# A change to a kernel

A Trainium2 kernel in raw Bass. Each change is traced through the code before it is run; then its result is given, and at the end why.

## The inputs

From the reference program:

~~~python
kernel_name = 'mk_prb_d1_jaxref_r8_12c2d6'
~~~

The reference program's inputs, by name, type and shape:

~~~text
L0_attn_hidden_states: float32 [4, 512, 512]
L0_attn_Wq: float32 [4096, 512]
L0_attn_Wk: float32 [1024, 512]
L0_attn_Wv: float32 [1024, 512]
L0_attn_Wo: float32 [512, 4096]
L0_attn_Wg: float32 [4096, 512]
L0_attn_Win: float32 [32, 512]
L0_attn_dt_bias: float32 [32]
L0_attn_A_log_bias: float32 [32]
L0_attn_gnorm_w: float32 [128]
L0_ffn_router_w: float32 [512, 16]
L0_ffn_router_b: float32 [16]
L0_ffn_router_bias: float32 [16]
L0_ffn_ew1: float32 [16, 512, 128]
L0_ffn_eb1: float32 [16, 128]
L0_ffn_ew2: float32 [16, 512, 128]
L0_ffn_eb2: float32 [16, 128]
L0_ffn_ew3: float32 [16, 128, 512]
L0_ffn_eb3: float32 [16, 512]
L0_ffn_sw1: float32 [512, 256]
L0_ffn_sb1: float32 [256]
L0_ffn_sw2: float32 [512, 256]
L0_ffn_sb2: float32 [256]
L0_ffn_sw3: float32 [256, 512]
L0_ffn_sb3: float32 [512]
~~~

## The kernel

This version passes the check below. Parts that the changes do not touch are left out, as marked.

~~~python
from contextlib import ExitStack
import numpy as np
import concourse.bass as bass
from concourse import mybir
F32 = mybir.dt.float32
F32R = mybir.dt.float32r
ALU = mybir.AluOpType
ACT = mybir.ActivationFunctionType
AX = mybir.AxisListType
P = 128
HID = 512
KC = HID // P
H, KV, D = 32, 8, 128
HG = H // KV
B, L = 4, 512
NCH = L // P
HALVES = 2
ROWS = B // HALVES
NT = ROWS * NCH
TOK = NT * P
E, GROUPS = 16, 4
EG = E // GROUPS
SLICES = E + 2
RMS_EPS = 1e-5
LN_EPS = 1e-5
MASKED = -1e30
LW = H + E
STEPS = KV * ROWS
ATT_PIECES = 6 + 14 * KV
FFN_PIECES = 4 * (SLICES + 1)
HALF_PIECES = ATT_PIECES + FFN_PIECES
PW = 3 * 512 // 4
BLOCKS = ROWS * SLICES
CONSTS = 16
CONST_DMAS = 9
def build(nc, x, wq, wg, wkv, wo, wlog, dtb, alog, gnw, rb, rbias, w123, b1, b2, b3, cos, sin, gdram, out):
    ctx = ExitStack()
    with ctx:
        def sb(name, shape, dt=F32):
            return ctx.enter_context(nc.sbuf_tensor(name, shape, dt))
        def pb(name):
            return ctx.enter_context(nc.psum_tensor(name, [P, 512], F32))
# ... lines 43 to 45 left out
        coef = sb("coef", [P, 4, NT, H])
# ... lines 47 to 55 left out
        wgh = sb("wgh", [P, KC, 512], F32R)
        wgl = sb("wgl", [P, KC, 512], F32R)
        woh = sb("woh", [P, HG, 512], F32R)
        wol = sb("wol", [P, HG, 512], F32R)
# ... lines 60 to 62 left out
        qh = sb("qh", [P, HG, 512], F32R)
# ... lines 64 to 68 left out
        vh = sb("vh", [P, 512], F32R)
        vl = sb("vl", [P, 512], F32R)
        vf = sb("vf", [P, 512])
# ... lines 72 to 74 left out
        gate = sb("gate", [P, HG, 512])
# ... lines 76 to 94 left out
        before = sb("before", [P, E, E])
# ... lines 96 to 99 left out
        gn = sb("gn", [P, 1])
# ... lines 101 to 118 left out
        def small(i):
            o = NT * LW + i * NH8
            return gflat[:, o:o + NH8].rearrange("p (t n) -> p t n", t=NT)
# ... lines 122 to 127 left out
        def route(o, n):
            return rflat[:, KC * LW + o:KC * LW + o + NT * n].rearrange("p (t n) -> p t n", t=NT)
# ... lines 130 to 134 left out
        PJ = [pb("PJ0"), pb("PJ1")]
        SC, TR, YI, YE, CS, OU = [pb(n) for n in ("SC", "TR", "YI", "YE", "CS", "OU")]
        STEP_N = {}
        def step_sem(name, n):
            s_ = ctx.enter_context(nc.semaphore(name))
            STEP_N[name] = (s_, n)
            return s_
        def sem(name):
            return ctx.enter_context(nc.semaphore(name))
# ... lines 144 to 150 left out
        LAGGED = {"oproj", "rsln", "rms", "zhi", "z", "accd", "zlo"}
        S = {k: sem("s_" + k) for k in per_step}
# ... lines 153 to 198 left out
        def value(name, s, half, k):
            n = per_step[name]
            if name in LAGGED:
                s = s + half
            return n * (s + 1) + k
        class At:
            def __init__(self, eng, s, half):
                self.eng, self.s, self.half = eng, s, half
            def wait(self, name, k):
                self.put(S[name], value(name, self.s, self.half, k))
            def before(self, name, k):
                self.put(S[name], value(name, self.s, self.half, k - per_step[name]))
            def put(self, semaphore, count):
                if self.eng is nc.sync:
                    hold(self.eng, semaphore, count)
                else:
                    self.eng.wait_ge(semaphore, count)
        def piece_base(half):
            return half * HALF_PIECES
        NPH = 3
        def hold(eng, semaphore, count):
            eng.wait_ge(semaphore, count)
            eng.sem_inc(passed, 1)
        def end_phase(eng, half, k):
            eng.drain().then_inc(phase, 1)
            hold(eng, phase, half * (4 * NPH) + 4 * (k + 2))
        def wkvflat(t, j):
            return t[:, 2 * j:2 * j + 2, :].rearrange("p a b -> p (a b)")
        HH, HL = [vwh, sth], [vwl, stl]
        FW = [(wqfh, wqfl), (wgfh, wgfl)]
        def z_lo(pool, at, c):
            at.wait("zhi", c + 1)
            nc.gpsimd.tensor_tensor(zl[:], yb[:, c, :], zh[:].bitcast(F32), ALU.subtract).then_inc(S["zlo"], 1)
        block = ctx.enter_context(nc.Block())
        @block.sync
        def _(sp):
# ... lines 235 to 247 left out
            def piece(half, n, src):
                hold(sp, wsplit_lo, piece_base(half) + n[0] + 1)
                sp.dma_start(stage[:, n[1], 0:src.shape[-1]], src).then_inc(stg[n[1]], 16)
            with sp.Fori(0, HALVES) as half:
# ... lines 252 to 270 left out
                with sp.Fori(0, KV) as kv:
                    kvn = (kv + 1) % KV
                    for b in range(ROWS):
                        s = half * STEPS + kv * ROWS + b
                        at = At(sp, s, half)
                        def gload(c):
                            if c < 2:
                                at.before("expg", c + 2)
                                at.before("gmask", c + 3)
                            elif c == 2:
                                at.wait("gmask", 1)
                            else:
                                at.wait("expg", 1)
                                at.wait("gmask", 2)
                            src = gdram[bass.ds(half, 1), bass.ds(kv * HG, HG), b * NCH + c, :]
                            src = src.rearrange("o h i -> (o h) i").partition_broadcast(P)
                            sp.dma_start(gbc[:, c % 2, :].rearrange("p (h i) -> p h i", h=HG), src).then_inc(
                                gb_in[c % 2], 16)
                        def att_piece(j, src):
                            piece(half, (6 + kv * 14 + j, j % 2), src)
                        def row(w, k, j):
                            return w[bass.ds(k, 1), j].rearrange("o p n -> (o p) n")
# ... lines 293 to 302 left out
                            gload(3)
                        else:
                            gload(0)
                            gload(1)
                            att_piece(6, row(wo, kv, 2))
                            att_piece(7, row(wo, kv, 3))
                            gload(2)
                            att_piece(8, row(wkv, kvn, 0))
                            att_piece(9, row(wkv, kvn, 1))
                            att_piece(10, row(wq, kvn, 0))
                            att_piece(11, row(wq, kvn, 1))
                            gload(3)
                            att_piece(12, row(wq, kvn, 2))
                            att_piece(13, row(wq, kvn, 3))
                def ffn_pieces(e, n0):
                    for i in range(4):
                        piece(half, (ATT_PIECES + n0 + i, i % 2),
                              w123[bass.ds(e, 1), :, i * PW:(i + 1) * PW].rearrange("o p n -> (o p) n"))
                ffn_pieces(0, 0)
                with sp.Fori(0, SLICES // 2) as ep:
                    for j in range(2):
# ... lines 324 to 330 left out
        def _(pool):
            g = nc.gpsimd
            made = [0]
            def link(ins):
                made[0] += 1
                ins.then_inc(const_made, 1)
                pool.wait_ge(const_made, made[0])
            for t, v in ((ones, 1.0), (ident, 0.0), (upper, 1.0), (amask, 0.0), (before, 1.0), (lneps, LN_EPS),
                         (rmseps, RMS_EPS), (one, 1.0), (gate18, 1.0), (rs, 1.0)):
# ... lines 340 to 350 left out
            def split_lo(half, n, hi_out, lo_out):
                pool.wait_ge(wsplit_hi, piece_base(half) + n[0] + 1)
                g.tensor_tensor(lo_out, stage[:, n[1], 0:lo_out.shape[-1]], hi_out.bitcast(F32), ALU.subtract).then_inc(wsplit_lo, 1)
            with pool.Fori(0, HALVES) as half:
                for j in range(2):
# ... lines 356 to 359 left out
                with pool.Fori(0, KV) as kv:
                    for b in range(ROWS):
                        s = half * STEPS + kv * ROWS + b
                        at = At(pool, s, half)
                        def w_lo(j, hi_out, lo_out):
                            split_lo(half, (6 + kv * 14 + j, j % 2), hi_out, lo_out)
                        def gmasked(c):
                            pool.wait_ge(gb_in[c % 2], (s * 2 + c // 2 + 1) * 16)
                            if c < 2:
                                at.before("wlo", c + 3)
                            else:
                                at.wait("wlo", c - 1)
                            g.tensor_tensor(gm[:, c % 2, :].rearrange("p (h i) -> p h i", h=HG),
                                            gbc[:, c % 2, :].rearrange("p (h i) -> p h i", h=HG),
                                            amask[:].unsqueeze(1).broadcast_to([P, HG, P]),
                                            ALU.add).then_inc(S["gmask"], 1)
                        def rope_lo(i, hi, lo):
                            at.wait("ropehi", i + 1)
                            g.tensor_tensor(lo, t2[:, (5 * b + i) % 2, :], hi.bitcast(F32),
                                            ALU.subtract).then_inc(S["ropelo"], 1)
                        gmasked(0)
                        gmasked(1)
                        rope_lo(0, kh[:], kl[:])
                        for j in range(4):
                            if j == 1:
                                at.wait("vhi", 1)
                                g.tensor_tensor(vl[:], vf[:], vh[:].bitcast(F32), ALU.subtract).then_inc(S["vlo"], 1)
                            rope_lo(j + 1, qh[:, j, :], ql[:, j, :])
                            if b == 0:
                                w_lo(j, wgh[:, j, :], wgl[:, j, :])
                            else:
                                w_lo(4 + j, woh[:, j, :], wol[:, j, :])
                        for c in range(NCH):
                            z_lo(pool, at, c)
                            if c < 2:
                                gmasked(c + 2)
                            if b == 1 and c < 3:
                                for j in (2 * c, 2 * c + 1):
                                    if j < 2:
                                        w_lo(8 + j, wkvflat(wkvh, j), wkvflat(wkvl, j))
                                    else:
                                        w_lo(8 + j, wqh[:, j - 2, :], wql[:, j - 2, :])
                at = At(pool, half * STEPS + STEPS, half)
                for c in range(NCH):
                    z_lo(pool, at, c)
                end_phase(pool, half, 1)
                def ffn_lo(j, n0):
                    for i in range(4):
                        o = slice(i * PW, (i + 1) * PW)
                        split_lo(half, (ATT_PIECES + n0 + i, i % 2), FW[j][0][:, o], FW[j][1][:, o])
                ffn_lo(0, 0)
                with pool.Fori(0, SLICES // 2) as ep:
                    for j in range(2):
                        for blk in range(2):
                            f = half * BLOCKS + ep * 4 + 2 * j + blk
                            pool.wait_ge(f_hi, f + 1)
                            g.tensor_tensor(HL[blk][:], gm[:, blk, :], HH[blk][:].bitcast(F32),
                                            ALU.subtract).then_inc(f_lo, 1)
                            if blk == 0:
                                ffn_lo(1 - j, ep * 8 + 4 * j + 4)
                end_phase(pool, half, 2)
        @block.scalar
        def _(act):
            a = nc.scalar
            def split_hi(half, n, hi_out, scale=None):
                act.wait_ge(stg[n[1]], ((piece_base(half) + n[0] - n[1]) // 2 + 1) * 16)
                if scale is not None:
                    src = stage[:, n[1], 0:hi_out.shape[-1]]
                    a.activation(src, src, ACT.Copy, scale=scale[0]).then_inc(wscaled, 1)
                    act.wait_ge(wscaled, scale[1])
                a.activation(hi_out, stage[:, n[1], 0:hi_out.shape[-1]], ACT.Copy).then_inc(wsplit_hi, 1)
            act.wait_ge(const_in, 16 * CONST_DMAS)
            act.wait_ge(const_made, CONSTS)
            a.activation(gn[:], gn[:], ACT.Copy, scale=0.5).then_inc(aseq, 1)
            a.activation(b1t[:], b1t[:], ACT.Copy, scale=0.5).then_inc(aseq, 1)
            a.activation(nA[:], nA[:], ACT.Exp).then_inc(aseq, 1)
            act.wait_ge(aseq, 3)
            with act.Fori(0, HALVES) as half:
# ... lines 438 to 451 left out
                act.wait_ge(to_act, half * 4 + 2)
                a.activation(ee, ee, ACT.Exp, scale=-1.0).then_inc(to_dve, 1)
                act.wait_ge(to_act, half * 4 + 3)
                a.activation(ll, uu, ACT.Ln).then_inc(to_dve, 1)
# ... lines 456 to 458 left out
                end_phase(act, half, 0)
                def rms_batch(at, half):
                    at.before("ssqc", 4)
                    a.activation(rs[:], rs[:], ACT.Ln, scale=1.0 / D, bias=rmseps[:, 0:1]).then_inc(S["rsln"], 1)
                    at.wait("rsln", 1)
                    a.activation(rs[:], rs[:], ACT.Exp, scale=-0.5).then_inc(S["rms"], 1)
                def z_hi(at, c):
                    at.wait("z", c + 1)
                    if c == 0:
                        at.before("oproj", 4)
                    else:
                        at.wait("oproj", c)
                    a.activation(zh[:], yb[:, c, :], ACT.Copy).then_inc(S["zhi"], 1)
                with act.Fori(0, KV) as kv:
                    for b in range(ROWS):
                        s = half * STEPS + kv * ROWS + b
                        at = At(act, s, half)
                        def w_hi(j, hi_out, scale=None):
                            split_hi(half, (6 + kv * 14 + j, j % 2), hi_out, scale)
                        def head(kind, c, h):
                            return hcoef[:, b, kind, c, h:h + 1]
                        def rope_hi(i, hi):
                            at.wait("rope", i + 1)
                            a.activation(hi, t2[:, (5 * b + i) % 2, :], ACT.Copy).then_inc(S["ropehi"], 1)
                        def decay(c):
                            at.wait("gmask", c + 1)
                            for h in range(HG):
                                gv = gm[:, c % 2, h * P:(h + 1) * P]
                                ins = a.activation(gv, gv, ACT.Exp, bias=head(0, c, h))
                            ins.then_inc(S["dec"], 1)
                        def exp_g(c):
                            at.wait("zlo", c + 1)
                            a.activation(yb[:, c, :], gbc[:, c % 2, :], ACT.Exp).then_inc(S["expg"], 1)
                        def vw_hi(c):
                            if c:
                                at.wait("cstate", c)
                            for h in range(HG):
                                ins = a.activation(vwh[:, h * P:(h + 1) * P], vf[:, c * P:(c + 1) * P], ACT.Copy,
                                                   scale=head(2, c, h))
                            ins.then_inc(S["vwhi"], 1)
                        at.wait("proj", 2)
                        a.activation(y2[:], PJ[1][:], ACT.Copy).then_inc(S["vraw"], 1)
                        rope_hi(0, kh[:])
                        rope_hi(1, qh[:, 0, :])
                        at.wait("tr", 1)
                        a.activation(vf[:], TR[:], ACT.Copy)
                        a.activation(vh[:], TR[:], ACT.Copy).then_inc(S["vhi"], 1)
                        rms_batch(at, half)
                        at.wait("tr", 2)
                        a.activation(knh[:], TR[:, 0:3 * P].rearrange("p (a b) -> p a b", a=3),
                                     ACT.Copy).then_inc(S["knhi"], 1)
                        for j in range(1, 4):
                            rope_hi(j + 1, qh[:, j, :])
                            for i in ((0, 1) if j == 1 else (j,)):
                                if b == 0:
                                    w_hi(i, wgh[:, i, :])
                                else:
                                    w_hi(4 + i, woh[:, i, :], (gn[:, 0:1], (half * KV + kv) * HG + i + 1))
                        at.wait("coef", 1)
                        decay(0)
                        vw_hi(0)
                        z_hi(at, 0)
                        for c in range(NCH):
                            if c:
                                z_hi(at, c)
                            at.wait("wsc", c + 1)
                            if c:
                                at.wait("yintra", c)
                            a.activation(wfh[:], gm[:, c % 2, :], ACT.Copy).then_inc(S["whi"], 1)
                            at.wait("proj", 7 + c)
                            at.before("u", 4)
                            a.activation(gate[:, c, :], PJ[c % 2][:], ACT.Tanh, scale=0.5).then_inc(S["tanh"], 1)
                            if c:
                                exp_g(c)
                            if c < 3:
                                at.wait("stt", c + 1)
                                if c:
                                    at.wait("yinter", c)
                                a.activation(sth[:], st[:], ACT.Copy).then_inc(S["sthi"], 1)
                                decay(c + 1)
                                if c < 2:
                                    vw_hi(c + 1)
                                if b == 1:
                                    for j in (2 * c, 2 * c + 1):
                                        w_hi(8 + j, wkvflat(wkvh, j) if j < 2 else wqh[:, j - 2, :])
                            if c:
                                at.wait("ssq", c)
                                a.activation(rs[:, c - 1, :], TR[:], ACT.Copy).then_inc(S["ssqc"], 1)
                            at.wait("y", c + 1)
                            a.activation(y2[:], yb[:, c, :], ACT.Square).then_inc(S["ysq"], 1)
                        at.wait("ssq", 4)
                        a.activation(rs[:, 3, :], TR[:], ACT.Copy).then_inc(S["ssqc"], 1)
                at = At(act, half * STEPS + STEPS, half)
                rms_batch(at, half)
                for c in range(NCH):
                    z_hi(at, c)
                end_phase(act, half, 1)
                def ffn_hi(j, n0):
                    for i in range(4):
                        split_hi(half, (ATT_PIECES + n0 + i, i % 2), FW[j][0][:, i * PW:(i + 1) * PW])
                ffn_hi(0, 0)
                with act.Fori(0, SLICES // 2) as ep:
                    for j in range(2):
                        for blk in range(2):
# ... lines 563 to 568 left out
                            a.activation(t2[:, blk, :], up[:], ACT.Identity, scale=0.5, bias=bias)
                            a.activation(gm[:, blk, :], up[:], ACT.Tanh, scale=0.5, bias=bias).then_inc(f_act, 1)
                            act.wait_ge(f_mul, f + 3)
                            act.wait_ge(f_down, (f + half) * 4 + 4)
# ... lines 573 to 578 left out
        def _(pe):
            def mm3(out_, a_hi, a_lo, b_hi, b_lo, first, last):
                nc.tensor.matmul(out_, a_hi, b_hi, start=first, stop=False)
                nc.tensor.matmul(out_, a_hi, b_lo, start=False, stop=False)
                return nc.tensor.matmul(out_, a_lo, b_hi, start=False, stop=last)
            pe.wait_ge(const_made, CONSTS)
            pe.wait_ge(const_in, 16 * CONST_DMAS)
            with pe.Fori(0, HALVES) as half:
# ... lines 587 to 612 left out
                for t in range(NT):
# ... lines 614 to 617 left out
                    if t:
                        pe.wait_ge(b3_added, half * NT + t)
                    nc.tensor.matmul(PJ[0][:], gateT, b3t, start=True, stop=True).then_inc(b3_done, 1)
                end_phase(pe, half, 0)
                def out_proj(at, c, row):
                    at.wait("zlo", c + 1)
                    if c == 0:
                        at.before("accd", 4)
                    else:
                        at.wait("accd", c)
                    for h in range(HG):
                        hs = slice(h * P, (h + 1) * P)
                        ins = mm3(OU[:], zh[:, hs], zl[:, hs], woh[:, h, :], wol[:, h, :], h == 0, h == HG - 1)
                    ins.then_inc(S["oproj"], 1)
                with pe.Fori(0, KV) as kv:
                    for b in range(ROWS):
                        s = half * STEPS + kv * ROWS + b
                        at = At(pe, s, half)
                        rows = slice(b * L, (b + 1) * L)
                        def weights(n):
                            pe.wait_ge(wsplit_lo, piece_base(half) + kv * 14 + 6 + n + 2)
                        def project(bank, wh_, wl_):
                            for k in range(KC):
                                ins = mm3(PJ[bank][:], wh_[k], wl_[k], xnh[:, k, rows], xnl[:, k, rows], k == 0,
                                          k == KC - 1)
                            ins.then_inc(S["proj"], 1)
                        def proj_q(j):
                            hs = slice(j * P, (j + 1) * P)
                            project(j % 2, [wqh[:, k, hs] for k in range(KC)], [wql[:, k, hs] for k in range(KC)])
                        def proj_g(j):
                            hs = slice(j * P, (j + 1) * P)
                            project(j % 2, [wgh[:, k, hs] for k in range(KC)], [wgl[:, k, hs] for k in range(KC)])
                        def scores(c):
                            if c == 0:
                                at.before("wsc", 4)
                            else:
                                at.wait("wsc", c)
                            cs = slice(c * P, (c + 1) * P)
                            mm3(SC[:].rearrange("p (h i) -> p h i", h=HG), kh[:, cs], kl[:, cs], qh[:, :, cs],
                                ql[:, :, cs], True, True).then_inc(S["score"], 1)
                        def chunk_state(c):
                            at.wait("vwlo", c + 1)
                            if c == 0:
                                at.before("stt", 3)
                            else:
                                at.wait("stt", c)
                            mm3(CS[:], knh[:, c, :], knl[:, c, :], vwh[:], vwl[:], True, True).then_inc(S["cstate"], 1)
                        def inter(c):
                            at.wait("stlo", c)
                            if c == 1:
                                at.before("yt", 3)
                            else:
                                at.wait("yt", c - 1)
                            cs = slice(c * P, (c + 1) * P)
                            for h in range(HG):
                                hs = slice(h * P, (h + 1) * P)
                                ins = mm3(YE[:, hs], sth[:, hs], stl[:, hs], qh[:, h, cs], ql[:, h, cs], True, True)
                            ins.then_inc(S["yinter"], 1)
                        def intra(c):
                            at.wait("wlo", c + 1)
                            if c == 0:
                                at.wait("vlo", 1)
                                at.before("y", 4)
                            else:
                                at.wait("y", c)
                            cs = slice(c * P, (c + 1) * P)
                            mm3(YI[:], vh[:, cs], vl[:, cs], wfh[:], wfl[:], True, True).then_inc(S["yintra"], 1)
                        def squares(c):
                            at.wait("ysq", c + 1)
                            if c:
                                at.wait("ssqc", c)
                            nc.tensor.matmul(TR[:], ones[:], y2[:], start=True, stop=True).then_inc(S["ssq"], 1)
# ... lines 690 to 695 left out
                        if b == 0:
                            weights(0)
                        at.wait("roperd", 1)
                        proj_q(0)
                        at.wait("vraw", 1)
# ... lines 701 to 705 left out
                        at.wait("rope", 1)
                        at.wait("vhi", 1)
                        for i in range(3):
                            ins = nc.tensor.transpose(TR[:, i * P:(i + 1) * P], t2[:, (5 * b) % 2, i * P:(i + 1) * P],
                                                      ident[:])
                        ins.then_inc(S["tr"], 1)
                        for j in (2, 3):
                            at.wait("roperd", j)
                            proj_q(j)
                        at.wait("knlo", 1)
                        at.wait("knhi", 1)
                        at.wait("ropelo", 5)
                        scores(0)
                        for c in range(NCH):
                            if b == 0:
                                weights(4)
                            if c < 2:
                                at.wait("roperd", 4 + c)
                            else:
                                at.wait("gated", c - 1)
                            proj_g(c)
                            if c < 3:
                                chunk_state(c)
                            if c:
                                inter(c)
                            if c < 3:
                                scores(c + 1)
                            intra(c)
                            if c:
                                squares(c - 1)
                            if b == 1:
                                weights(8)
                            out_proj(at, c, 1 - b)
                        squares(3)
                at = At(pe, half * STEPS + STEPS, half)
                for c in range(NCH):
                    out_proj(at, c, 1)
                end_phase(pe, half, 1)
                def down(f, blk, j):
                    pe.wait_ge(f_lo, f + 2)
                    for t, bank in enumerate((SC, YI, YE, OU)):
                        ts = slice(t * P, (t + 1) * P)
                        pe.wait_ge(f_acc, (f + half) * 4 + t + 1)
                        mm3(bank[:], HH[blk][:, ts], HL[blk][:, ts], FW[j][0][:, 1024:1536], FW[j][1][:, 1024:1536],
                            True, True).then_inc(f_down, 1)
# ... lines 751 to 767 left out
        def _(dve):
            v = nc.vector
            PRO = 64
            dve.wait_ge(const_made, CONSTS)
            dve.wait_ge(const_in, 16 * CONST_DMAS)
            with dve.Fori(0, HALVES) as half:
                n = [0]
                def link(ins):
                    n[0] += 1
                    ins.then_inc(dseq, 1)
                    dve.wait_ge(dseq, half * PRO + n[0])
# ... lines 779 to 789 left out
                def normalise(t):
                    if t >= 2:
                        dve.wait_ge(xt_tr, half * NT + t - 1)
                    v.tensor_scalar(t2[:, t % 2, :], acc[:, t, :], mv[:, t, 0:1], rstd[:, t:t + 1], ALU.subtract,
                                    ALU.mult).then_inc(xt_made, 1)
                normalise(0)
                for t in range(NT):
# ... lines 797 to 800 left out
                    v.tensor_tensor(xnl[:, :, ts], PJ[t % 2][:].rearrange("p (k n) -> p k n", k=KC),
                                    xnh[:, :, ts].bitcast(F32), ALU.subtract).then_inc(xt_lo, 1)
                    if t == 0:
                        dve.wait_ge(wl_hi, half + 1)
                        v.tensor_tensor(wll, wlraw, wlh.bitcast(F32), ALU.subtract).then_inc(wl_lo, 1)
                def bc(ap, shape, axis):
                    return ap.unsqueeze(axis).broadcast_to(shape)
# ... lines 808 to 811 left out
                link(v.tensor_reduce(mx1[:, :, 0], lgr, AX.X, ALU.max))
                v.tensor_tensor(sm, lgr, mx1.broadcast_to([P, NT, E]), ALU.subtract).then_inc(to_act, 1)
                link(v.tensor_tensor(zz, lg[:, :, 0:H], bc(dtbb[:], [P, NT, H], 1), ALU.add))
                link(v.tensor_scalar(dd, zz, -1.0, None, ALU.mult))
                v.tensor_tensor(ee, zz, dd, ALU.max).then_inc(to_act, 1)
                dve.wait_ge(to_dve, half * 5 + 2)
                link(v.tensor_scalar(uu, ee, 1.0, None, ALU.add))
                v.tensor_scalar(dd, uu, 1.0, None, ALU.subtract).then_inc(to_act, 1)
                dve.wait_ge(to_dve, half * 5 + 3)
                link(v.tensor_scalar(gg, dd, 0.0, None, ALU.is_equal))
# ... lines 822 to 827 left out
                link(v.tensor_tensor(gg, dt, bc(nA[:], [P, NT, H], 1), ALU.mult))
                v.tensor_scalar(gg, gg, -1.0, None, ALU.mult).then_inc(g_made, 1)
                dve.wait_ge(cums, half + 1)
                link(v.tensor_copy(gcum, SC[:, 0:NH8]))
                gc3 = gcum.rearrange("p (t n) -> p t n", t=NT)
                last3 = YI[:, 0:NH8].rearrange("p (t n) -> p t n", t=NT)
                v.tensor_scalar(negG, gc3, -1.0, None, ALU.mult).then_inc(gcum_made, 1)
                v.tensor_tensor(wdec, last3, gc3, ALU.subtract)
                v.tensor_copy(cdec, last3).then_inc(to_act, 1)
# ... lines 837 to 844 left out
                def ranks(out_, vals, m, t0, nt):
                    w = nt * m * m
                    gt = yflat[:, 0:w].rearrange("p (t a b) -> p t a b", t=nt, a=m)
                    eq = yflat[:, 1024:1024 + w].rearrange("p (t a b) -> p t a b", t=nt, a=m)
                    vt = vals[:, t0:t0 + nt, :]
                    shape = [P, nt, m, m]
                    link(v.tensor_tensor(gt, bc(vt, shape, 2), bc(vt, shape, 3), ALU.is_gt))
                    link(v.tensor_tensor(eq, bc(vt, shape, 2), bc(vt, shape, 3), ALU.is_equal))
                    link(v.tensor_tensor(eq, eq, bc(before[:, 0:m, 0:m], shape, 1), ALU.mult))
                    link(v.tensor_tensor(gt, gt, eq, ALU.add))
                    link(v.tensor_reduce(out_[:, t0:t0 + nt, :], gt, AX.X, ALU.add))
# ... lines 856 to 863 left out
                ranks(rk, mk, E, 4, 4)
                v.scalar_tensor_tensor(gate18[:, :, 1:E + 1], rk, 2.0, sc_, ALU.is_lt, ALU.mult).then_inc(gate_made, 1)
                dve.wait_ge(to_dve, half * 5 + 5)
                v.tensor_tensor(wdec, wdec, dt, ALU.mult)
                for t in range(NT):
# ... lines 869 to 872 left out
                    dve.wait_ge(b3_done, half * NT + t + 1)
                    v.tensor_tensor(acc[:, t, :], acc[:, t, :], PJ[0][:], ALU.add).then_inc(b3_added, 1)
                v.memset(yb[:], 0.0)
                v.memset(rs[:], 1.0)
                assert n[0] <= PRO
                dve.sem_inc(dseq, PRO - n[0])
                end_phase(dve, half, 0)
                def late_z(at, c):
                    at.wait("rms", 1)
                    at.before("u", c + 1)
                    v.tensor_tensor(yb[:, c, :], yb[:, c, :], rs[:, c, :], ALU.mult).then_inc(S["z"], 1)
                def late_acc(at, c, row):
                    at.wait("oproj", c + 1)
                    tile = acc[:, row * NCH + c, :]
                    v.tensor_tensor(tile, tile, OU[:], ALU.add).then_inc(S["accd"], 1)
                with dve.Fori(0, KV) as kv:
                    for b in range(ROWS):
                        s = half * STEPS + kv * ROWS + b
                        at = At(dve, s, half)
                        def head(kind, c, h):
                            return hcoef[:, b, kind, c, h:h + 1]
                        def rope(i, bank):
                            slot = (5 * b + i) % 2
                            at.wait("proj", (1, 3, 4, 5, 6)[i])
                            if i < 2:
                                at.before("ropelo", 4 + i)
                            else:
                                at.wait("ropelo", i - 1)
                            if i == 2:
                                at.wait("tr", 2)
                            if i:
                                at.wait("rope", i)
                            else:
                                at.before("rope", 5)
                            hd = D // 2
                            v.tensor_tensor(t1[:], PJ[bank][:], cosb[:], ALU.mult)
                            v.tensor_tensor(t2[0:hd, slot, :], PJ[bank][hd:D, :], sinb[0:hd, :], ALU.mult)
                            v.tensor_tensor(t2[hd:D, slot, :], PJ[bank][0:hd, :], sinb[hd:D, :],
                                            ALU.mult).then_inc(S["roperd"], 1)
                            at.wait("roperd", i + 1)
                            v.tensor_tensor(t2[:, slot, :], t1[:], t2[:, slot, :], ALU.add).then_inc(S["rope"], 1)
                        def weigh(c):
                            at.wait("score", c + 1)
                            at.wait("dec", c + 1)
                            for h in range(HG):
                                hs = slice(h * P, (h + 1) * P)
                                ins = v.scalar_tensor_tensor(gm[:, c % 2, hs], SC[:, hs], head(1, c, h),
                                                             gm[:, c % 2, hs], ALU.mult, ALU.mult)
                            ins.then_inc(S["wsc"], 1)
                        def vw_lo(c):
                            at.wait("vwhi", c + 1)
                            for h in range(HG):
                                hs = slice(h * P, (h + 1) * P)
                                ins = v.scalar_tensor_tensor(vwl[:, hs], vf[:, c * P:(c + 1) * P], head(2, c, h),
                                                             vwh[:, hs].bitcast(F32), ALU.mult, ALU.subtract)
                            ins.then_inc(S["vwlo"], 1)
                        v.tensor_copy(hcoef[:, b], coef[:, :, b * NCH:(b + 1) * NCH, bass.ds(kv * HG, HG)]).then_inc(
                            S["coef"], 1)
                        at.wait("coef", 1)
                        rope(0, 0)
                        rope(1, 0)
                        rope(2, 1)
                        at.wait("knhi", 1)
                        v.tensor_tensor(knl[:], TR[:, 0:3 * P].rearrange("p (a b) -> p a b", a=3),
                                        knh[:].bitcast(F32), ALU.subtract).then_inc(S["knlo"], 1)
                        rope(3, 0)
                        rope(4, 1)
                        late_z(at, 0)
                        vw_lo(0)
                        weigh(0)
                        for c in range(NCH):
                            at.wait("whi", c + 1)
                            v.tensor_tensor(wfl[:], gm[:, c % 2, :], wfh[:].bitcast(F32),
                                            ALU.subtract).then_inc(S["wlo"], 1)
                            at.wait("tanh", c + 1)
                            v.scalar_tensor_tensor(gate[:, c, :], gate[:, c, :], 1.0, PJ[c % 2][:], ALU.add,
                                                   ALU.mult).then_inc(S["gated"], 1)
                            if c < 3:
                                at.wait("cstate", c + 1)
                                if c == 0:
                                    v.tensor_copy(st[:], CS[:]).then_inc(S["stt"], 1)
                                else:
                                    at.wait("sthi", c)
                                    at.wait("stt", c)
                                    for h in range(HG):
                                        hs = slice(h * P, (h + 1) * P)
                                        ins = v.scalar_tensor_tensor(st[:, hs], st[:, hs], head(3, c, h),
                                                                     CS[:, hs], ALU.mult, ALU.add)
                                    ins.then_inc(S["stt"], 1)
                            if c:
                                at.wait("yinter", c)
                                at.wait("expg", c)
                                v.tensor_tensor(yb[:, c, :], YE[:], yb[:, c, :], ALU.mult).then_inc(S["yt"], 1)
                            if c < 3:
                                at.wait("sthi", c + 1)
                                v.tensor_tensor(stl[:], st[:], sth[:].bitcast(F32), ALU.subtract).then_inc(
                                    S["stlo"], 1)
                                weigh(c + 1)
                                if c < 2:
                                    vw_lo(c + 1)
                            at.wait("yintra", c + 1)
                            if c:
                                at.wait("yt", c)
                                v.tensor_tensor(yb[:, c, :], YI[:], yb[:, c, :], ALU.add).then_inc(S["y"], 1)
                            else:
                                at.wait("zlo", 1)
                                v.tensor_copy(yb[:, 0, :], YI[:]).then_inc(S["y"], 1)
                            if c < 3:
                                late_z(at, c + 1)
                            late_acc(at, c, 1 - b)
                        for c in range(NCH):
                            at.wait("ysq", c + 1)
                            if c == 0:
                                at.wait("gated", 4)
                            yv = yb[:, c, :].rearrange("p (h i) -> p h i", h=HG)
                            v.tensor_tensor(yv, yv, gate[:, :, c * P:(c + 1) * P], ALU.mult).then_inc(S["u"], 1)
                at = At(dve, half * STEPS + STEPS, half)
                for c in range(NCH):
                    late_z(at, c)
# ... lines 992 to 994 left out
                def add_down(f, blk, col):
                    for t, bank in enumerate((SC, YI, YE, OU)):
                        dve.wait_ge(f_down, (f + half) * 4 + t + 5)
                        tile = acc[:, blk * NCH + t, :]
                        v.scalar_tensor_tensor(tile, bank[:], gate18[:, blk * NCH + t, bass.ds(col, 1)], tile,
                                               ALU.mult, ALU.add).then_inc(f_acc, 1)
                with dve.Fori(0, SLICES // 2) as ep:
                    v.tensor_copy(fb1[:], b1t[:, bass.ds(ep * 2, 2)]).then_inc(f_bias, 1)
                    for j in range(2):
                        for blk in range(2):
# ... lines 1005 to 1007 left out
                            dve.wait_ge(f_act, f + 1)
                            v.scalar_tensor_tensor(gv, gv, 1.0, t2[:, blk, :], ALU.add, ALU.mult).then_inc(f_silu, 1)
                            dve.wait_ge(f_silu, f + 1)
                            v.scalar_tensor_tensor(gv, [PJ[1], CS][blk][:], b2t[:, bass.ds(e, 1)], gv, ALU.add,
                                                   ALU.mult).then_inc(f_mul, 1)
                            add_down(f, 1 - blk, e + 1 if blk else e)
                add_down((half + 1) * BLOCKS, 1, SLICES)
                end_phase(dve, half, 2)
_OUT = (HALVES, NT, P, HID)
def kernel(**inputs):
# ... lines 1018 to 1022 left out
    def by_group(w, n):
        return w.reshape(KV, n, KC, P).transpose(0, 2, 3, 1)
# ... lines 1025 to 1027 left out
    def up(we, ws):
        w = np.concatenate([we, ws.reshape(HID, 2, P).transpose(1, 0, 2)])
        return w.reshape(SLICES, KC, P, P).transpose(0, 2, 1, 3).reshape(SLICES, P, HID)
# ... lines 1031 to 1049 left out
    for name, w in arrays.items():
        w = np.ascontiguousarray(w)
        feed[f"in_{name}"] = w
        args[name] = nc.dram_tensor(f"in_{name}", w.shape, mybir.dt.from_np(w.dtype), kind="ExternalInput").ap()
    args["gdram"] = nc.dram_tensor("decay_exponents", (HALVES, H, NT, P), F32, kind="Internal").ap()
    args["out"] = nc.dram_tensor("out", _OUT, F32, kind="ExternalOutput").ap()
# ... lines 1056 to 1059 left out
~~~

## The check

Each version is built for the chip and then run in the instruction-level simulator with its race detector on. The run must end, and the outputs must be finite and agree with the reference within bounds. A version can fail by a data race, a semaphore race, a deadlock, NaN or inf, wrong values, a read of memory that it has not written, or a refusal by the build. The simulator fills memory that was never written with NaN and refuses most reads of bytes that still belong to an earlier tile.

## Change 1, to the kernel above

~~~diff
--- before.py
+++ after.py
@@ -309,9 +309,9 @@
                             gload(2)
                             att_piece(8, row(wkv, kvn, 0))
                             att_piece(9, row(wkv, kvn, 1))
+                            gload(3)
                             att_piece(10, row(wq, kvn, 0))
                             att_piece(11, row(wq, kvn, 1))
-                            gload(3)
                             att_piece(12, row(wq, kvn, 2))
                             att_piece(13, row(wq, kvn, 3))
                 def ffn_pieces(e, n0):
@@ -378,27 +378,30 @@
                             g.tensor_tensor(lo, t2[:, (5 * b + i) % 2, :], hi.bitcast(F32),
                                             ALU.subtract).then_inc(S["ropelo"], 1)
                         gmasked(0)
-                        gmasked(1)
                         rope_lo(0, kh[:], kl[:])
+                        z_lo(pool, at, 0)
+                        at.wait("vhi", 1)
+                        g.tensor_tensor(vl[:], vf[:], vh[:].bitcast(F32), ALU.subtract).then_inc(S["vlo"], 1)
                         for j in range(4):
-                            if j == 1:
-                                at.wait("vhi", 1)
-                                g.tensor_tensor(vl[:], vf[:], vh[:].bitcast(F32), ALU.subtract).then_inc(S["vlo"], 1)
                             rope_lo(j + 1, qh[:, j, :], ql[:, j, :])
-                            if b == 0:
-                                w_lo(j, wgh[:, j, :], wgl[:, j, :])
-                            else:
-                                w_lo(4 + j, woh[:, j, :], wol[:, j, :])
-                        for c in range(NCH):
-                            z_lo(pool, at, c)
-                            if c < 2:
-                                gmasked(c + 2)
-                            if b == 1 and c < 3:
+                            if j == 0:
+                                gmasked(1)
+                            else:
+                                for i in ((0, 1), (2, 3), ())[j - 1]:
+                                    if b == 0:
+                                        w_lo(i, wgh[:, i, :], wgl[:, i, :])
+                                    else:
+                                        w_lo(4 + i, woh[:, i, :], wol[:, i, :])
+                        for c in range(NCH - 1):
+                            z_lo(pool, at, c + 1)
+                            if b == 1:
                                 for j in (2 * c, 2 * c + 1):
                                     if j < 2:
                                         w_lo(8 + j, wkvflat(wkvh, j), wkvflat(wkvl, j))
                                     else:
                                         w_lo(8 + j, wqh[:, j - 2, :], wql[:, j - 2, :])
+                            if c < 2:
+                                gmasked(c + 2)
                 at = At(pool, half * STEPS + STEPS, half)
                 for c in range(NCH):
                     z_lo(pool, at, c)
@@ -492,55 +495,64 @@
                         def vw_hi(c):
                             if c:
                                 at.wait("cstate", c)
+                            else:
+                                at.wait("vhi", 1)
                             for h in range(HG):
                                 ins = a.activation(vwh[:, h * P:(h + 1) * P], vf[:, c * P:(c + 1) * P], ACT.Copy,
                                                    scale=head(2, c, h))
                             ins.then_inc(S["vwhi"], 1)
+                        def weight_hi(i):
+                            if b == 0:
+                                w_hi(i, wgh[:, i, :])
+                            else:
+                                w_hi(4 + i, woh[:, i, :], (gn[:, 0:1], (half * KV + kv) * HG + i + 1))
+                        def silu_gate(c):
+                            at.wait("proj", 7 + c)
+                            if c == 0:
+                                at.before("u", 4)
+                            a.activation(gate[:, c, :], PJ[c % 2][:], ACT.Tanh, scale=0.5).then_inc(S["tanh"], 1)
+                        rms_batch(at, half)
                         at.wait("proj", 2)
                         a.activation(y2[:], PJ[1][:], ACT.Copy).then_inc(S["vraw"], 1)
                         rope_hi(0, kh[:])
-                        rope_hi(1, qh[:, 0, :])
+                        z_hi(at, 0)
                         at.wait("tr", 1)
                         a.activation(vf[:], TR[:], ACT.Copy)
                         a.activation(vh[:], TR[:], ACT.Copy).then_inc(S["vhi"], 1)
-                        rms_batch(at, half)
+                        rope_hi(1, qh[:, 0, :])
+                        at.wait("coef", 1)
+                        vw_hi(0)
                         at.wait("tr", 2)
                         a.activation(knh[:], TR[:, 0:3 * P].rearrange("p (a b) -> p a b", a=3),
                                      ACT.Copy).then_inc(S["knhi"], 1)
-                        for j in range(1, 4):
-                            rope_hi(j + 1, qh[:, j, :])
-                            for i in ((0, 1) if j == 1 else (j,)):
-                                if b == 0:
-                                    w_hi(i, wgh[:, i, :])
-                                else:
-                                    w_hi(4 + i, woh[:, i, :], (gn[:, 0:1], (half * KV + kv) * HG + i + 1))
-                        at.wait("coef", 1)
+                        rope_hi(2, qh[:, 1, :])
+                        weight_hi(0)
+                        weight_hi(1)
                         decay(0)
-                        vw_hi(0)
-                        z_hi(at, 0)
+                        rope_hi(3, qh[:, 2, :])
+                        weight_hi(2)
+                        weight_hi(3)
+                        rope_hi(4, qh[:, 3, :])
+                        silu_gate(0)
                         for c in range(NCH):
-                            if c:
-                                z_hi(at, c)
                             at.wait("wsc", c + 1)
                             if c:
                                 at.wait("yintra", c)
                             a.activation(wfh[:], gm[:, c % 2, :], ACT.Copy).then_inc(S["whi"], 1)
-                            at.wait("proj", 7 + c)
-                            at.before("u", 4)
-                            a.activation(gate[:, c, :], PJ[c % 2][:], ACT.Tanh, scale=0.5).then_inc(S["tanh"], 1)
-                            if c:
-                                exp_g(c)
                             if c < 3:
+                                z_hi(at, c + 1)
                                 at.wait("stt", c + 1)
                                 if c:
                                     at.wait("yinter", c)
                                 a.activation(sth[:], st[:], ACT.Copy).then_inc(S["sthi"], 1)
-                                decay(c + 1)
-                                if c < 2:
-                                    vw_hi(c + 1)
                                 if b == 1:
                                     for j in (2 * c, 2 * c + 1):
                                         w_hi(8 + j, wkvflat(wkvh, j) if j < 2 else wqh[:, j - 2, :])
+                                if c < 2:
+                                    vw_hi(c + 1)
+                                decay(c + 1)
+                                silu_gate(c + 1)
+                                exp_g(c + 1)
                             if c:
                                 at.wait("ssq", c)
                                 a.activation(rs[:, c - 1, :], TR[:], ACT.Copy).then_inc(S["ssqc"], 1)
@@ -712,30 +724,36 @@
                         for j in (2, 3):
                             at.wait("roperd", j)
                             proj_q(j)
+                        if b == 0:
+                            out_proj(at, 0, 1 - b)
+                            weights(4)
+                        at.wait("roperd", 4)
+                        proj_g(0)
+                        if b == 1:
+                            weights(8)
+                            out_proj(at, 0, 1 - b)
                         at.wait("knlo", 1)
                         at.wait("knhi", 1)
                         at.wait("ropelo", 5)
                         scores(0)
                         for c in range(NCH):
-                            if b == 0:
-                                weights(4)
-                            if c < 2:
-                                at.wait("roperd", 4 + c)
-                            else:
-                                at.wait("gated", c - 1)
-                            proj_g(c)
                             if c < 3:
                                 chunk_state(c)
                             if c:
                                 inter(c)
                             if c < 3:
+                                if c == 0:
+                                    at.wait("roperd", 5)
+                                else:
+                                    at.wait("gated", c)
+                                proj_g(c + 1)
+                            intra(c)
+                            if c < 3:
                                 scores(c + 1)
-                            intra(c)
                             if c:
                                 squares(c - 1)
-                            if b == 1:
-                                weights(8)
-                            out_proj(at, c, 1 - b)
+                            if c < 3:
+                                out_proj(at, c + 1, 1 - b)
                         squares(3)
                 at = At(pe, half * STEPS + STEPS, half)
                 for c in range(NCH):
@@ -929,24 +947,29 @@
                         v.tensor_copy(hcoef[:, b], coef[:, :, b * NCH:(b + 1) * NCH, bass.ds(kv * HG, HG)]).then_inc(
                             S["coef"], 1)
                         at.wait("coef", 1)
+                        def gated(c):
+                            at.wait("tanh", c + 1)
+                            v.scalar_tensor_tensor(gate[:, c, :], gate[:, c, :], 1.0, PJ[c % 2][:], ALU.add,
+                                                   ALU.mult).then_inc(S["gated"], 1)
                         rope(0, 0)
+                        late_z(at, 0)
                         rope(1, 0)
                         rope(2, 1)
+                        vw_lo(0)
                         at.wait("knhi", 1)
                         v.tensor_tensor(knl[:], TR[:, 0:3 * P].rearrange("p (a b) -> p a b", a=3),
                                         knh[:].bitcast(F32), ALU.subtract).then_inc(S["knlo"], 1)
                         rope(3, 0)
                         rope(4, 1)
-                        late_z(at, 0)
-                        vw_lo(0)
+                        gated(0)
                         weigh(0)
                         for c in range(NCH):
+                            late_acc(at, c, 1 - b)
+                            if c < 3:
+                                late_z(at, c + 1)
                             at.wait("whi", c + 1)
                             v.tensor_tensor(wfl[:], gm[:, c % 2, :], wfh[:].bitcast(F32),
                                             ALU.subtract).then_inc(S["wlo"], 1)
-                            at.wait("tanh", c + 1)
-                            v.scalar_tensor_tensor(gate[:, c, :], gate[:, c, :], 1.0, PJ[c % 2][:], ALU.add,
-                                                   ALU.mult).then_inc(S["gated"], 1)
                             if c < 3:
                                 at.wait("cstate", c + 1)
                                 if c == 0:
@@ -967,9 +990,9 @@
                                 at.wait("sthi", c + 1)
                                 v.tensor_tensor(stl[:], st[:], sth[:].bitcast(F32), ALU.subtract).then_inc(
                                     S["stlo"], 1)
-                                weigh(c + 1)
                                 if c < 2:
                                     vw_lo(c + 1)
+                                gated(c + 1)
                             at.wait("yintra", c + 1)
                             if c:
                                 at.wait("yt", c)
@@ -978,8 +1001,7 @@
                                 at.wait("zlo", 1)
                                 v.tensor_copy(yb[:, 0, :], YI[:]).then_inc(S["y"], 1)
                             if c < 3:
-                                late_z(at, c + 1)
-                            late_acc(at, c, 1 - b)
+                                weigh(c + 1)
                         for c in range(NCH):
                             at.wait("ysq", c + 1)
                             if c == 0:
~~~

### Trace

1. Hunks in order.
 - Sync, `b == 1`: `gload(3)` moves ahead of pieces 10 and 11. Touches `gbc` slot 1, `gb_in[1]`, `stage`.
 - Pool: `z_lo(0)` and the `vl` split move up, `gmasked(1)` goes after `rope_lo(1)`, weight splits are regrouped, and a loop of 3 runs `z_lo(c+1)`, splits, `gmasked(c+2)`. Touches `zl`, `vl`, `gm`.
 - Scalar: `rms_batch` first, `z_hi(0)` before `tr`, `vw_hi(0)` early with a `vhi` wait, weights and `decay(0)` interleaved with ropes, `silu_gate(c+1)` and `exp_g(c+1)` one trip earlier. Touches `rs`, `zh`, `vwh`, `gate`, `yb`, PJ.
 - PE: `out_proj(0)` and `proj_g(0)` before `scores(0)`; in the loop `proj_g(c+1)`, `intra(c)`, `scores(c+1)`, `out_proj(c+1)`. Touches PJ, OU, SC.
 - Vector, three hunks: `late_z(0)`, `vw_lo(0)`, `gated(0)` earlier; `late_acc(c)` and `late_z(c+1)` at the trip's start; `gated(c+1)` before `y`; `weigh(c+1)` after it.

2. Counts per step. `z_lo`: 1 + 3 = 4. `gmasked`: 0, 1, then 2, 3. Pool tuple `((0, 1), (2, 3), ())[j - 1]` for j = 1, 2, 3 gives splits 0 to 3; the loop gives 8 to 13. Scalar weights 0 to 3 in order, so `wscaled` still meets `+ i + 1`. `tanh`: 1 + 3. `expg`: c+1 = 1, 2, 3, three as before. `gated`, `z`, `accd`, `oproj`, `proj_g`: four each. Every semaphore keeps its incrementing engine and its order of meaning, so no wait can be met by a different increment.

3. Does the new `gload(3)` place close a cycle? It waits `expg` 1 and `gmask` 2. `exp_g(1)` is in scalar trip 0, behind `w_hi(8)` and `w_hi(9)`, whose pieces the sync queue issues earlier. Piece 9 needs low parts through piece 7, which Pool makes before its loop. `gmasked(1)` is before that also. Piece 10 then needs low part 8, made in Pool trip 0. `gmasked(3)` follows `w_lo(10)` and `w_lo(11)`, both behind `gload(3)` on sync, whose waits are already met from trip 0. Forward only. For `b == 0` the sync order is left out except for its final `gload(3)`; it is not altered.

4. `gbc` contents. `exp_g(c+1)` reads slot (c+1)%2 right after `decay(c+1)`, which waits `gmask` c+2, so Pool has already waited on `gb_in` for that chunk. Slot 1 is refilled only after `expg` 1; the next step's `gload(0)` and `gload(1)` wait `expg` 2 and 3. Safe in both directions.

5. `gm` slots. `gmasked(2)` overwrites slot 0 after `at.wait("wlo", 1)`: `wfl(0)` is the last reader, and it waited on `whi`, the scalar reader. `gmasked(3)` waits `wlo` 2 likewise. `decay` to `weigh` to `whi` to `wlo` stays chained by `dec`, `wsc`, `whi`.

6. Head of a step, traced for a cycle. Scalar begins with `rms_batch`, waiting only for its own `ssqc`. Vector runs `rope(0)`, then `late_z(0)` (`rms` 1, `u` 1 of the previous step). Scalar `rope_hi(0)`, `z_hi(0)` (previous `oproj` 4, already issued), `tr` 1, `vhi`. PE needs `vhi` for the second transposes; the lines before `at.wait("rope", 1)` are partly left out, but they are unchanged. `rope_hi(1)` needs `rope(1)`, which needs `proj` 3. `vw_hi(0)` then releases `vw_lo(0)`, ahead of `rope(3)`. Scalar reaches `vw_hi(0)` before its `tr` 2 wait, so that insertion holds nothing back.

7. Can `rope(3)` and `rope(4)` stall? `rope(3)` needs `ropelo` 2: Pool is at `gmasked(0)`, `rope_lo(0)`, `z_lo(0)`, `vl`, `rope_lo(1)`, all supplied. `rope(4)` needs `ropelo` 3, so `rope_hi(2)`, which comes before the weights. `rope_lo(3)` lies behind `w_lo(0)` and `w_lo(1)`, whose high parts scalar issues before `decay(0)`; that needs only `gmask` 1. PE at `weights(4)` or `weights(8)` waits for the fourth split; scalar issues it after `rope_hi(3)`, from `proj` 5, already queued on PE. This clears.

8. Weight buffers. With `b == 1`, `woh` is overwritten by `weight_hi` after `rope_hi(2)`. Its last old reader is `out_proj(3)` of the `b == 0` step, in PE trip 2, before this step's `proj` 4; the PSUM page of the Trainium skill says matmuls start and complete in program order. The new read follows `weights(8)`, i.e. eight pieces of this kv. With `b == 0`, `out_proj(0)` reads the previous kv's `woh`, and `proj_g(0)` follows `weights(4)`. `wgh` is rewritten after the previous `proj_g(3)` by the same chain.

9. PJ banks. `proj_g(0)` writes PJ0 after `roperd` 4 (`rope(3)`, the last reader). `proj_g(1)` writes PJ1 after `roperd` 5. For c = 1, `proj_g(2)` to PJ0 waits `gated` 1; for c = 2, `proj_g(3)` to PJ1 waits `gated` 2. `gated` itself waits `tanh`, so the scalar and vector reads of a bank do not overlap either. The skill's PSUM page makes even two reads by different engines a collision, and that wait is what excludes it.

10. The loop, trip c = 1, for a cycle. PE: `chunk_state(1)` (`vwlo` 2, from vector trip 0; `stt` 1), `inter(1)` (`stlo` 1), `proj_g(2)`, `intra(1)` (`wlo` 2, `y` 1), `scores(2)` (`wsc` 2), `squares(0)` (`ysq` 1), `out_proj(2)` (`zlo` 3, `accd` 2). Vector: `late_acc(1)` (`oproj` 2, PE trip 0), `late_z(2)`, `wfl(1)` after `whi` 2, `stt`, `yt` (`expg` 1, scalar trip 0), `stl`, `vw_lo(2)`, `gated(2)` needing `tanh` 3. Scalar reaches `silu_gate(2)` after `vw_hi(2)` (`cstate` 2) and `decay(2)` (`gmask` 3, needing `wlo` 1); `proj` 9 precedes `intra(1)` on PE. Then `y` 2, `weigh(2)` from `score` 3. Trip 0 omits `inter`; trip 2 omits `vw_hi`; trip 3 has no look-ahead. No edge points back.

11. `yb` and `zh`. `exp_g(c+1)` overwrites `yb[:, c+1]` after `zlo` c+2, which implies `zhi` and `z`. `z_hi(c+1)` rewrites `zh` after `oproj` c+1, and that matmul waited on the Pool reader. `yb[:, 0]` is copied after `zlo` 1.

12. `rs`, `vf`, `vwh`, `gate`. `rs[:, c-1]` is copied in trip c, after `z_hi(c)` waited for `z` c+1, so `late_z(c-1)` has read it. Is `vf` complete when `vw_hi(0)` reads it? The added `at.wait("vhi", 1)` is on the following scalar instruction, and the skill describes ScalarE's queue as strict FIFO. `vwh`'s previous `chunk_state(2)` is covered by scalar's `stt` 3 wait. The `u` 4 wait kept at c = 0 covers all of `gate`, since `u` 4 ends the previous step's readers.

13. SC, YI, TR, OU. `scores(c+1)` waits `wsc` c+1; `intra(c)` waits `y` c; `out_proj` waits `accd`. `squares(0)` writes TR after `knlo` and `knhi`, both waited before `scores(0)`. `y2` is rewritten only after `ssq`.

14. Weighing. No fault was found. The riskiest new access is `silu_gate(c+1)` on a PJ bank one trip ahead, closed by `at.wait("gated", c)` before `proj_g(c+1)`; after it comes the early `exp_g(c+1)`, closed by `at.wait("zlo", c + 1)`. What remains is risk in the hidden PE lines at the step's head. The forecast is a pass.

Verdict before the run: it passes the check (chance of passing: 88 in 100).

### Result

The version passed the check.

## Why change 1 passed

A near version failed with a data race:

~~~text
RaceCondition: Single-core race (core 0)
READ(vf) without proper synchronization with prior op WRITE(vf) which is Activation instruction #30, but this READ is only synchronized with Activation instructions through #27.
Prior Instruction I-1345 : ACT Activation wait:S[s_tr]>=R[Activation_tmp_1342] out=[dt.float32@vf_set:[[512, 128], [1, 512]]] in=[dt.float32@TR_set:[[512, 128], [1, 512]], 0, 1, 0] func=ActivationFunctionType.Copy 
Current Instruction I-1354 : ACT Activation wait:S[s_coef]>=R[Activation_tmp_1351] out=[dt.float32r@vwh_set:[[512, 128], [1, 128]]] in=[dt.float32@vf_set:[[512, 128], [1, 128]], 0, dt.float32@hcoef_set+32:[[128, 128], [1, 1]], 0] func=ActivationFunctionType.Copy 
~~~

From that version to this one:

~~~diff
--- before.py
+++ after.py
@@ -496,4 +496,6 @@
                             if c:
                                 at.wait("cstate", c)
+                            else:
+                                at.wait("vhi", 1)
                             for h in range(HG):
                                 ins = a.activation(vwh[:, h * P:(h + 1) * P], vf[:, c * P:(c + 1) * P], ACT.Copy,
~~~

The change could most easily break where `vw_hi(0)` moves up to sit soon after `a.activation(vf[:], TR[:], ACT.Copy)`. That `vf` write increments nothing. The next instruction, the `vh` copy, increments `S["vhi"]`, and the new `at.wait("vhi", 1)` in the `else` branch makes the read of `vf` wait for it.

The near version differs only by those two added lines. Its message names the pair: I-1354 writes `vwh_set` from `vf_set` after a wait on `s_coef`, while I-1345, which writes `vf_set`, is Activation #30. The reader is ordered only through #27, since `coef` comes from the vector engine and says nothing of `vf`.

The kernel before the change had no such line. There `vw_hi(0)` came after `rms_batch`, whose `at.wait("rsln", 1)` waited on a later ACT instruction, and after `at.wait("tr", 2)`, for which PE had waited on `vhi`. The change moves `rms_batch` ahead of the `vf` write and `vw_hi(0)` ahead of `tr` 2, so both protections go.

The deciding rule comes from the message: program order on ACT does not order a read after a write. The VectorE page of the Trainium skill measured stale same-engine reads, among them a ScalarE accumulator output used as the next `scale`. This pair on a chip is not run.

The trace in hindsight. The forecast was right. Step 12 decided it: it asked whether `vf` is complete when `vw_hi(0)` reads it and closed that with `at.wait("vhi", 1)`. Step 6 treated the same wait only as a deadlock question, and step 14 ranked the PJ reads as riskiest, without naming `vf`.

Step 13 is false in "`y2` is rewritten only after `ssq`": the `Square` of trip 0 overwrites the `vraw` copy with no `ssq` wait between; scalar has by then waited for `tr` 1 and 2 and `y` 1. The PE lines that read that copy are left out. Two details are loose without changing a conclusion: in step 4 `exp_g(c+1)` does not come right after `decay(c+1)`, since `silu_gate(c + 1)` stands between, and in step 6 `rms_batch` waits for its own `rsln` as well as `ssqc`.

Steps 3 and 6 rested partly on left-out sync and PE lines; the pass settles those doubts for the simulator.

To carry over. When a read is moved up on the engine that wrote the buffer, check for a wait on that engine's own write or a later increment of it; here the `rsln` wait in `rms_batch` and the `tr` 2 wait, both ahead of `vw_hi(0)` before the change, had been supplying that order for `vf`.
